# A change to a kernel

A Trainium2 kernel in raw Bass. Each change is traced through the code before it is run; then its result is given, and at the end why.

## The inputs

From the reference program:

~~~python
kernel_name = 'mk_gnn_resnorm_d4_gnn_r8_8f13f9'
~~~

The reference program's inputs, by name, type and shape:

~~~text
x: float32 [1250, 512]
src: int32 [21250]
dst: int32 [21250]
edge_type_32: int32 [21250]
edge_type_8: int32 [21250]
edge_weight: float32 [21250]
edge_weight1: float32 [21250, 1]
node_vec1: float32 [1250, 1]
L0_gnn_basis0: float32 [4, 512, 512]
L0_gnn_comp0: float32 [8, 4]
L0_gnn_bias0: float32 [512]
L0_gnn_loop0: float32 [512, 512]
L0_gnn_basis1: float32 [4, 512, 512]
L0_gnn_comp1: float32 [8, 4]
L0_gnn_bias1: float32 [512]
L0_gnn_loop1: float32 [512, 512]
L1_gnn_bases: float32 [8, 512, 512]
L1_gnn_w_comp: float32 [32, 8]
L1_gnn_h_bias: float32 [512]
L2_gnn_W1: float32 [512, 512]
L2_gnn_b1: float32 [512]
L2_gnn_W2: float32 [512, 512]
L2_gnn_b2: float32 [512]
L3_gnn_f_w1: float32 [64, 16]
L3_gnn_f_b1: float32 [16]
L3_gnn_f_w2: float32 [16, 16]
L3_gnn_f_b2: float32 [16]
L3_gnn_s1_w: float32 [4, 16, 512]
L3_gnn_s1_b: float32 [4, 512]
L3_gnn_b1_w: float32 [4, 16, 512]
L3_gnn_b1_b: float32 [4, 512]
L3_gnn_wq: float32 [4, 512, 512]
L3_gnn_bq: float32 [4, 512]
L3_gnn_wk: float32 [4, 512, 512]
L3_gnn_bk: float32 [4, 512]
L3_gnn_wv: float32 [4, 512, 512]
L3_gnn_bv: float32 [4, 512]
L3_gnn_wo: float32 [4, 512, 512]
L3_gnn_bo: float32 [4, 512]
L3_gnn_s2_w: float32 [4, 16, 512]
L3_gnn_s2_b: float32 [4, 512]
L3_gnn_b2_w: float32 [4, 16, 512]
L3_gnn_b2_b: float32 [4, 512]
L3_gnn_m_w1: float32 [4, 512, 512]
L3_gnn_m_b1: float32 [4, 512]
L3_gnn_m_w2: float32 [4, 512, 512]
L3_gnn_m_b2: float32 [4, 512]
~~~

## The kernel

This version passes the check below. Parts that the changes do not touch are left out, as marked.

~~~python
from dataclasses import dataclass
import concourse.bass as bass
from concourse import mybir
F32R = mybir.dt.float32r
F32, I32, BF16, F16 = mybir.dt.float32, mybir.dt.int32, mybir.dt.bfloat16, mybir.dt.float16
ALU = mybir.AluOpType
ACT = mybir.ActivationFunctionType
AX = mybir.AxisListType
ds = bass.ds
DVE, PE, POOL, ACTE = (mybir.EngineType.DVE, mybir.EngineType.PE, mybir.EngineType.Pool, mybir.EngineType.Activation)
P = 128
N = 1250
NT = -(-N // P)
NP = NT * P
D = 512
KC = D // P
E = 21250
T = -(-E // (4 * P)) * 4
RING, LANDINGS = 16, 8
PAD_DST = NP - 1
HEADS, BLOCKS = 4, 4
DH = D // HEADS
HALF = NT // 2
# ... lines 24 to 30 left out
PER_GROUP = 2
QUERY_GROUPS = NT // PER_GROUP
# ... lines 33 to 45 left out
class Path:
    def __init__(self, shift, unroll):
        self.shift, self.nodes = shift, 1 << shift
        self.windows = NP >> shift
        self.steps = -(-(T + self.windows - 1) // unroll) * unroll
        assert self.steps - T <= self.windows
PATH0, PATH1 = Path(5, 16), Path(4, 4)
CELLS = HIGHS * PATH0.nodes
class Semaphore:
    def __init__(self, nc, name):
        self.sem, self.total = nc.alloc_semaphore(name), 0
class Signal:
    def __init__(self, semaphore, unit):
        self.semaphore, self.unit, self.base, self.n = semaphore, unit, semaphore.total, 0
    def inc(self):
        self.n += 1
        self.semaphore.total += self.unit
        return self.semaphore.sem, self.unit
# ... lines 64 to 67 left out
class Arena:
    def __init__(self, nc):
        self.nc, self.at, self.n = nc, -(-nc.sbuf_base // 64) * 64, 0
        self.end = nc.sbuf_usable_end
# ... lines 72 to 83 left out
        self.at = -(-self.at // 64) * 64
# ... lines 85 to 87 left out
        at = self.at
        loaded = self.new(name, shape)
        self.at = at
        return loaded, self.new(name + "_lo", shape, F32R)
class Chip:
    def __init__(self, nc, A, out):
        self.nc, self.A, self.out = nc, A, out
        self.pe, self.act, self.dve, self.pool, self.sp = nc.tensor, nc.scalar, nc.vector, nc.gpsimd, nc.sync
        self.engines = (self.pe, self.act, self.dve, self.pool, self.sp)
        self.M = Arena(nc)
        self.semaphores = {}
        self.psum = nc.alloc_psum_tensor("banks", [P, 8, 512], F32)
        self.bank = [self.psum[:, b, :] for b in range(8)]
    def event(self, name, unit=1):
        if name not in self.semaphores:
            self.semaphores[name] = Semaphore(self.nc, name)
        return Signal(self.semaphores[name], unit)
    def landed(self, name):
        return self.event(name, 16)
    def rows(self, name):
        return self.nc.dram_tensor(name, (NP, D), F32, kind="Internal").ap()
# ... lines 109 to 118 left out
def prepare(C):
    nc, A, M = C.nc, C.A, C.M
    pe, act, dve, pool, sp = C.engines
    bank = C.bank
    C.ident = M.new("ident", [P, P])
    C.ones = M.new("ones", [P, P])
    C.zero = M.new("zero", [P, 1])
    C.eps = M.new("eps", [P, 1])
    flag = M.new("unsorted", [1, 1], I32)
    C.stat = M.new("ln_stats", [P, HALF, 6])
    C.mv = M.new("ln_mean_var", [P, HALF, 2])
    C.rstd = M.new("ln_rstd", [P, HALF, 1])
    C.big = M.new("big", [P, 1])
    C.after_small = M.align()
    C.window_of_step = {p: M.new("window_of_step", [1, p.steps], I32) for p in (PATH0, PATH1)}
    C.after_constants = M.at
    C.iota = iota = M.new("iota", [P, 2 * P])
    C.src_i = M.new("src_index", [P, T], I32)
    C.by_step = {PATH1: M.new("registers_by_step", [1, PATH1.steps // BATCH, 3, BATCH], I32)}
    C.end_of_window = {PATH1: M.new("end_of_window", [1, PATH1.windows], I32)}
    C.steps_of_tile = {PATH1: M.new("steps_of_tile", [1, T], I32)}
    C.place = {PATH1: M.new("place_in_window", [P, PATH1.steps])}
    C.coef = {"L1": M.new("coef_L1", [P, 8, PATH1.steps])}
    C.after_layer1_edges = M.at
    C.by_step[PATH0] = M.new("registers_by_step", [1, PATH0.steps // BATCH, 3, BATCH], I32)
    C.end_of_window[PATH0] = M.new("end_of_window", [1, PATH0.windows], I32)
    C.steps_of_tile[PATH0] = M.new("steps_of_tile", [1, T], I32)
    C.place[PATH0] = M.new("place_in_window", [P, PATH0.steps])
    C.row_in_window = M.new("row_in_window", [P, PATH0.steps])
    C.src_low = M.new("src_low", [P, PATH0.steps])
    M.align()
    C.first_coefficients = M.at
    C.coef["L0a"] = M.new("coef_L0a", [P, 4, PATH0.steps])
    C.coef["L0b"] = M.new("coef_L0b", [P, 4, PATH0.steps])
    C.kindT = {p: M.new("types_by_step", [P, len(chunks(p.steps)), P], BF16) for p in (PATH0, PATH1)}
    C.weights = {p: M.new("weights", [P, p.steps]) for p in (PATH0, PATH1)}
    C.ident16 = M.new("ident_16bit", [P, P], BF16)
    C.onehot = M.new("relation_onehot", [P, 2, 4 * P])
    shared = C.landed("comp_in"), C.event("relations_numbered")
    of0 = Coefficients(C, PATH0, 8, [(C.coef["L0a"], "L0_gnn_comp0"), (C.coef["L0b"], "L0_gnn_comp1")], (4, 5), (6, 7), *shared)
    C.of_layer1 = Coefficients(C, PATH1, 32, [(C.coef["L1"], "L1_gnn_w_comp")], (4,), (5, 6), *shared)
    of0.begin()
    C.after_edges = M.at
# ... lines 162 to 173 left out
    this, after = (M.new(n, [P, 2, P], I32) for n in ("dst_this", "dst_after"))
# ... lines 175 to 190 left out
    product, taken = C.event("steps_product"), C.event("steps_taken")
    def load_edges(lists, signal):
# ... lines 193 to 197 left out
        for c, rows in chunks(T):
            for before in range(2):
                skip = 1 if before and c == 0 else 0
                sp.dma_start(ends[skip:rows, c, before:before + 1],
                             flat[c * P + skip - before:c * P + rows - before, P - 1:P],
                             allow_slow_non_contiguous=True).then_inc(*signal.inc())
    products = []
# ... lines 205 to 229 left out
    def on_dve_first():
# ... lines 231 to 248 left out
        for c, rows in chunks(T):
            dve.tensor_copy(this_f[0:rows, c, :], this[0:rows, c, :]).then_inc(*compared.inc())
            dve.tensor_copy(after_f[0:rows, c, :], after[0:rows, c, :]).then_inc(*compared.inc())
# ... lines 252 to 270 left out
    space = M.at
    M.at = C.after_edges
    C.G0 = M.new("G", [P, PATH0.windows, D])
    C.after_G = M.at
    M.at += 4 * (RING * D + SELECTORS * P)
    C.counting = CountBuffers(C)
    M.at = space
# ... lines 278 to 316 left out
    def divide_sources():
# ... lines 318 to 324 left out
        for c, rows in chunks(T):
            dve.scalar_tensor_tensor(whole["lows"][0:rows, c, :], high[0:rows, c, :], -float(LOW),
                                     whole["src"][0:rows, c, :], ALU.mult, ALU.add).then_inc(*converted.inc())
            dve.scalar_tensor_tensor(whole["rows"][0:rows, c, :], whole["dst"][0:rows, c, :], float(HIGHS),
                                     high[0:rows, c, :], ALU.mult, ALU.add).then_inc(*converted.inc())
# ... lines 330 to 334 left out
    def take(n):
        p, kind, q = products[n]
        got = bank[n % 4][:, 0:p.steps]
        dve.wait_ge(*product(n + 1))
        if kind == "windows":
            by_batch = got[0:1, :].rearrange("a (b s) -> a b s", s=BATCH)
            dve.tensor_scalar(C.by_step[p][:, :, 0, :], by_batch, float(T - 1), 1.0, ALU.min,
                              ALU.add).then_inc(*keyed.inc())
            dve.tensor_tensor(start[p][:], iota[:, 0:p.steps], got, ALU.subtract).then_inc(*taken.inc())
            dve.wait_ge(*taken(n + 1))
            dve.tensor_scalar(C.window_of_step[p][:], start[p][0:1, :], 1.0, None, ALU.add).then_inc(*keyed.inc())
# ... lines 346 to 352 left out
        elif kind == "ends":
            dve.tensor_tensor(C.end_of_window[p][:], bank[n % 4][0:1, 0:p.windows], iota[0:1, 1:p.windows + 1],
                              ALU.add).then_inc(*taken.inc())
        elif kind == "last":
            dve.tensor_scalar(C.steps_of_tile[p][:], bank[n % 4][0:1, 0:T], 1.0, None, ALU.add).then_inc(*taken.inc())
# ... lines 358 to 365 left out
        elif kind == "rows":
            dve.wait_ge(*keyed.now())
            dve.scalar_tensor_tensor(C.row_in_window[:], start[p][:], -float(HIGHS), got, ALU.mult,
                                     ALU.add).then_inc(*taken.inc())
# ... lines 370 to 373 left out
    def on_dve():
# ... lines 375 to 383 left out
        for p in paths:
            dve.tensor_tensor(key[p][:, :, 0], key[p][:, :, 0], group[:], ALU.add).then_inc(*keyed.inc())
            dve.scalar_tensor_tensor(key[p][:, :, 1], key[p][:, :, 1], -1.0, group[:], ALU.add,
                                     ALU.add).then_inc(*keyed.inc())
        dve.wait_ge(*keyed.now())
        mark_steps(PATH0)
        C.marked = {PATH0: hot.now()}
# ... lines 391 to 393 left out
        C.converted = {PATH0: converted.now()}
# ... lines 395 to 400 left out
        C.marked[PATH1], C.converted[PATH1] = hot.now(), converted.now()
# ... lines 402 to 404 left out
    def multiply(n):
        p, kind, q = products[n]
        if n >= 4:
            pe.wait_ge(*taken(n - 4 + 1))
        if kind in ("windows", "sources"):
            pe.wait_ge(*C.marked[p])
            pe.wait_ge(*C.converted[p])
        halves = range(2) if kind in ("dst", "rows", "lows", "sources") else range(1)
        parts = [(c, rows, h) for c, rows in chunks(T) for h in halves]
        for m, (c, rows, h) in enumerate(parts):
            to, lhs, rhs, first, last = bank[n % 4][:, 0:p.steps], None, None, m == 0, m == len(parts) - 1
            if kind == "windows":
                lhs, rhs = ones16[0:rows, :], hit[p][0:rows, c, 0, :]
            elif kind == "ends":
                to = bank[n % 4][0:1, 0:p.windows]
                lhs, rhs = ones16[0:rows, 0:1], over[p][0:rows, c, :]
            elif kind == "kinds":
                steps = min(P, p.steps - q * P)
                to = bank[n % 4][0:steps, 0:P]
                lhs, rhs = onehot16[p][0:rows, c, q * P:q * P + steps], kind16[p][0:rows, c, :]
            elif kind == "last":
                to, first, last = bank[n % 4][0:1, c * P:c * P + rows], True, True
                lhs, rhs = key[p][0:rows, c, 0:1], C.ident[0:rows, 0:rows]
            elif kind == "sources":
                to, first, last = bank[n % 4][:, c * P:c * P + rows], h == 0, h == 1
                lhs, rhs = parts16["src"][0:rows, c, h, :], C.ident16[0:rows, 0:rows]
            elif kind == "weights":
                lhs, rhs = loaded[weight_of[p]][0:rows, c, :], onehot[p][0:rows, c, :]
            else:
                lhs, rhs = parts16[kind][0:rows, c, h, :], onehot16[p][0:rows, c, :]
            ins = pe.matmul(to, lhs, rhs, start=first, stop=last)
        ins.then_inc(*product.inc())
# ... lines 437 to 445 left out
    pool.wait_ge(*taken(at_product[PATH0, "sources", 0] + 1))
    for engine in (pe, act, pool):
# ... lines 448 to 451 left out
    C.tables_made = [taken.now(), of0.weighed.now(), keyed.now()]
def sort_edges(C, load_edges):
    nc, A, M = C.nc, C.A, C.M
    pe, act, dve, pool, sp = C.engines
# ... lines 456 to 458 left out
    before = M.new("comes_before", [P, piece])
# ... lines 460 to 514 left out
    for engine in C.engines:
        engine.wait_ge(*numbered.now())
        for token in (moved.now(), counting.now(), placed.now()):
# ... lines 518 to 520 left out
    for engine in C.engines:
        engine.wait_ge(*reloaded.now())
class Coefficients:
    def __init__(self, C, path, relations, tables, spread_banks, pick_banks, comp_in, numbered):
        M = C.M
        self.C, self.path, self.relations, self.tables = C, path, relations, tables
        self.spread_banks, self.pick_banks = spread_banks, pick_banks
        self.per = P // relations
        self.groups = -(-path.steps // self.per)
        self.batches = [range(g, min(g + 4, self.groups)) for g in range(0, self.groups, 4)]
        self.nb = sum(out.shape[1] for out, _ in tables)
        self.cols = self.per * self.nb
        self.per_bank = 512 // self.cols
        self.comp = M.new("comp", [P, self.nb])
        self.blocks = M.new("comp_blocks", [P, self.per, self.nb])
        self.step_i, self.step = M.new("step_in_group_int", [P, 1], I32), M.new("step_in_group", [P, 1])
        self.relation = M.new("relation", [P, 1])
        self.comp_in, self.numbered, self.laid = comp_in, numbered, None
    def begin(self):
        C = self.C
        self.spreaded, self.compared = C.event("types_spread"), C.event("types_compared")
        self.picked, self.weighed = C.event("comp_picked"), C.event("coefficients")
    def load(self):
        C, at = self.C, 0
        for out, name in self.tables:
            n = out.shape[1]
            C.sp.dma_start(self.comp[:, at:at + n], C.A[name]).then_inc(*self.comp_in.inc())
            at += n
    def number(self, partition_i, partition):
# ... lines 550 to 555 left out
        dve.scalar_tensor_tensor(self.relation[:], self.step[:], -float(self.relations), partition[:, 0:1], ALU.mult,
                                 ALU.add).then_inc(*self.numbered.inc())
    def block(self):
        C, dve, per, nb = self.C, self.C.dve, self.per, self.nb
# ... lines 560 to 566 left out
    def lay_pickers(self, copy, signal):
        C, groups = self.C, P // self.per
        self.pickers = C.M.new("step_pickers", [P, groups, P], BF16)
        copy(self.pickers[:].rearrange("p g (q r) -> p g q r", r=self.relations),
             C.ident16[:].rearrange("p (g q r) -> p g q r", g=groups, r=1).to_broadcast(
                 [P, groups, self.per, self.relations])).then_inc(*signal.inc())
        self.laid = signal.now()
    def lay(self, copy, signal):
        self.begin()
        self.lay_pickers(copy, signal)
# ... lines 577 to 579 left out
        C, pe = self.C, self.C.pe
# ... lines 581 to 592 left out
        C, dve = self.C, self.C.dve
# ... lines 594 to 600 left out
        C, pe = self.C, self.C.pe
# ... lines 602 to 614 left out
        C, dve, b = self.C, self.C.dve, self.complete(k)
# ... lines 616 to 619 left out
        at = 0
# ... lines 621 to 642 left out
    PACE = 9
    def beside_on_pe(self, s):
        k, at = divmod(s, self.PACE)
# ... lines 646 to 650 left out
        k, at = divmod(s, self.PACE)
# ... lines 652 to 656 left out
BATCH = 4
COUNTED = 255
SELECTORS, AHEAD = 3 * BATCH, 2 * BATCH
SUM_BANKS = 4
def aggregate(C, name, path, nb, rows, G, ready, counting=None, beside=()):
    nc, M, bank, psum = C.nc, C.M, C.bank, C.psum
    pe, act, dve, pool, sp = C.engines
    space, steps, windows, co = M.at, path.steps, path.windows, C.coef[name]
# ... lines 665 to 668 left out
    tiles_landed, multiplied = C.event(f"tiles_landed_{name}"), C.event(f"multiplied_{name}")
# ... lines 670 to 672 left out
    turned, taken = C.event("G_turned"), {act: C.event("G_taken_act"), dve: C.event("G_taken")}
# ... lines 674 to 683 left out
    def gather(t):
# ... lines 685 to 687 left out
        pool.indirect_dma_start(xs[:, (t + 1) % RING, :], None, rows, index).then_inc(*gathered[t % LANDINGS].inc())
# ... lines 689 to 694 left out
    def on_pool():
# ... lines 696 to 698 left out
        for token in ready:
# ... lines 700 to 703 left out
        for first in range(RING, T, BATCH):
            over = [v & COUNTED for v in table(C.steps_of_tile[path][0:1, first - RING:first - RING + BATCH], POOL, 1, steps)]
            for t in range(first, first + BATCH):
                pool.wait_ge(multiplied.semaphore.sem, over[t - first])
# ... lines 708 to 717 left out
    def turn(j):
# ... lines 719 to 724 left out
        for k in range(KC):
# ... lines 726 to 731 left out
            ins.then_inc(*turned.inc())
    def take(n, engine):
        j, k = divmod(n, KC)
        engine.wait_ge(*turned(n + 1))
# ... lines 736 to 745 left out
        banks = [within(v, SUM_BANKS - 1) for v in entries[2 * BATCH:]]
# ... lines 747 to 752 left out
    def on_pe():
        for token in ready:
            pe.wait_ge(*token)
        tiles, rows_of, sums, counts = batch(0)
        for s in range(steps):
# ... lines 758 to 762 left out
            pe.matmul(sums[s % BATCH], sel[:, s % SELECTORS, :], rows_of[s % BATCH], start=False, stop=False,
                      skip_group_check=True).then_inc(*multiplied.inc())
# ... lines 765 to 772 left out
    def on_act():
        for token in ready:
# ... lines 775 to 783 left out
        for w in range(windows):
# ... lines 785 to 787 left out
            act.wait_ge(multiplied.semaphore.sem, over[w % BATCH])
            act.copy(G[:, w, :], psum[:, b, :]).then_inc(*summed.inc())
# ... lines 790 to 802 left out
    def select(s, window):
        at = s % SELECTORS
        if s >= SELECTORS:
            dve.wait_ge(*multiplied(s - SELECTORS + 1))
# ... lines 807 to 815 left out
    def on_dve():
        for token in ready:
# ... lines 818 to 820 left out
        for s in range(steps + AHEAD):
# ... lines 822 to 825 left out
            if s >= AHEAD:
                for work in beside:
# ... lines 828 to 835 left out
    assert multiplied.base == tiles_landed.base == cleared.base == 0
    on_pool()
    on_act()
    on_sp()
    on_pe()
    on_dve()
    M.at = space
    if counting:
        C.count_store = CountStore(C, counting, counted(windows))
    half = HALF * KC
    return Turned([token.now() for token in taken.values()],
                  [taken[e](taker[:half].count(e)) for e in (act, dve) if e in taker[:half]],
                  [multiplied(steps), selected.now()])
@dataclass
class Turned:
    all: list
# ... lines 852 to 893 stand in the diff
        self.stored = C.landed("count_stored")
    def row(self, j):
        sp = self.C.sp
        if j == 0:
            sp.wait_ge(*self.summed)
        sp.dma_start(tile_rows(self.C.count_rows, j), self.count[:, j, :]).then_inc(*self.stored.inc())
def basis_lhs(nb, G, b):
    return lambda k, js: G[:, js[0] * nb:(js[0] + len(js)) * nb, k * P:(k + 1) * P].rearrange(
        "p (j b) n -> p j b n", b=nb)[:, :, b, :]
def plain_lhs(xT):
    return lambda k, js: xT[:, k, js[0] * P:(js[0] + len(js)) * P].rearrange("p (j n) -> p j n", n=P)
class Norm:
    def __init__(self, C):
        self.C = C
        self.chain, self.measured = C.event("ln_chain"), C.event("ln_measured")
        self.rooted, self.normed = C.event("ln_rooted"), C.event("ln_normed")
    def moments(self, tiles):
        C, dve, chain, n = self.C, self.C.dve, self.chain, len(tiles)
# ... lines 912 to 918 left out
        C, dve, chain = self.C, self.C.dve, self.chain
# ... lines 920 to 923 left out
        C, dve = self.C, self.C.dve
# ... lines 925 to 927 left out
        C, act = self.C, self.C.act
# ... lines 929 to 931 left out
        C, dve, n = self.C, self.C.dve, len(tiles)
# ... lines 933 to 938 left out
class TransposeX:
    def __init__(self, C, x, xT, at):
        self.C, self.x, self.xT, self.at = C, x, xT, at
        self.later = at + 3 * KC + 2
        self.x_in = C.landed("x_in")
        self.turned, self.by_act, self.by_dve = C.event("x_turned"), C.event("xT_act"), C.event("xT_dve")
    def tiles(self, part):
        return range(part * HALF, (part + 1) * HALF)
    def load(self, part):
        C, sp = self.C, self.C.sp
        if part == 0:
            C.count_stored = C.count_store.stored.now()
            sp.wait_ge(*C.count_stored)
        rows = slice(part * HALF * P, (part + 1) * HALF * P)
        sp.dma_start(self.x[:, part * HALF:(part + 1) * HALF, :],
                     C.A["x"][rows, :].rearrange("(j p) d -> p j d", p=P)).then_inc(*self.x_in.inc())
    def on_pe(self, part, free=()):
        C, pe = self.C, self.C.pe
        pe.wait_ge(*self.x_in(part + 1))
        for token in free:
            pe.wait_ge(*token)
        for j in self.tiles(part):
# ... lines 961 to 964 left out
            ins.then_inc(*self.turned.inc())
    def moved(self, j):
        return self.xT[:, :, j * P:(j + 1) * P], self.C.bank[5 + j % 3][:].rearrange("p (k n) -> p k n", k=KC)
    def on_act(self, part):
        act = self.C.act
        for j in self.tiles(part):
            if j % 2 == 0:
                act.wait_ge(*self.turned(j + 1))
                act.copy(*self.moved(j)).then_inc(*self.by_act.inc())
        act.wait_ge(*self.by_act(((part + 1) * HALF + 1) // 2))
        act.wait_ge(*self.by_dve((part + 1) * HALF // 2))
    def on_dve(self, part):
        C, dve = self.C, self.C.dve
        if part == 0:
            dve.wait_ge(*C.count_stored)
        for j in self.tiles(part):
            if j % 2:
                dve.wait_ge(*self.turned(j + 1))
                dve.tensor_copy(*self.moved(j)).then_inc(*self.by_dve.inc())
class Hidden:
    def __init__(self, C, h, hT, rows):
        self.C, self.h, self.hT, self.rows = C, h, hT, rows
        self.relued = C.event("relued"), C.event("hidden")
        self.turned = C.event("tile_turned")
        self.by_act, self.by_dve = C.event("turned_by_act"), C.event("turned_by_dve")
        self.stored = [C.landed(f"tile{s}_stored") for s in range(HALF)]
    def done(self):
        return [self.by_act.now(), self.by_dve.now()]
# ... lines 993 to 1003 left out
        sp = self.C.sp
# ... lines 1005 to 1007 left out
    def turn(self, j):
        C, pe = self.C, self.C.pe
# ... lines 1010 to 1015 left out
        ins.then_inc(*self.turned.inc())
# ... lines 1017 to 1024 left out
    def wait_for_slot(self, engine, j):
        if j >= HALF:
            engine.wait_ge(*self.stored[j % HALF](1))
            engine.wait_ge(*self.turned(j - HALF + 1))
    def on_act(self, half):
        C, act = self.C, self.C.act
# ... lines 1031 to 1034 left out
        for j in self.tiles(half, 1):
            act.wait_ge(*self.turned(j + 1))
            act.copy(*self.moved(j)).then_inc(*self.by_act.inc())
# ... lines 1038 to 1043 left out
    def on_dve(self, half):
        C, dve = self.C, self.C.dve
# ... lines 1046 to 1050 left out
        for j in self.tiles(half, 0):
            dve.wait_ge(*self.turned(j + 1))
            dve.tensor_copy(*self.moved(j)).then_inc(*self.by_dve.inc())
class ResidualNorm:
    def __init__(self, C, tile, rows, loads=None):
        self.C, self.tile, self.rows, self.loads = C, tile, rows, loads
        self.added = C.event("residual_added")
        self.ln = Norm(C)
        self.stored = [C.landed(f"tile{j}_stored") for j in range(HALF)]
        self.tile_in = [C.landed(f"tile{j}_in") for j in range(HALF)]
    def wait_for_bank(self, j):
        self.C.pe.wait_ge(*self.added(j + 1))
    def beside_tile(self, j):
        pass
    def load(self, half):
        sp = self.C.sp
        if half:
            sp.wait_ge(*self.half_read)
        for j in range(half * HALF, (half + 1) * HALF):
            sp.dma_start(self.tile(j), tile_rows(self.loads, j)).then_inc(*self.tile_in[j % HALF].inc())
    def on_sp_first(self):
        if self.loads is not None:
            self.load(0)
    def on_sp(self, half):
        if self.loads is not None and half == 0:
            self.load(1)
# ... lines 1077 to 1092 left out
    def between_on_dve(self, o):
        if o == 1:
            self.add(0)
        if 2 <= o < HALF + 2:
            self.ln.moment(o - 2, self.tile(o - 2))
        if o == HALF + 1:
            self.ln.add_eps(HALF)
        if o == HALF + 3:
            self.ln.norm([self.tile(j) for j in range(HALF)], 1)
    def add(self, half):
        C, dve = self.C, self.C.dve
        dve.wait_ge(*self.summed(half + 1))
        for j in range(half * HALF, (half + 1) * HALF):
            if self.loads is not None:
                dve.wait_ge(*self.tile_in[j % HALF](half + 1))
            dve.tensor_tensor(self.tile(j), C.bank[j % HALF][:], self.tile(j), ALU.add).then_inc(*self.added.inc())
        dve.wait_ge(*self.added.now())
    def on_dve(self, half):
        tiles = [self.tile(j) for j in range(half * HALF, (half + 1) * HALF)]
# ... lines 1112 to 1118 stand in the diff
    weight_parts = M.new("weight_parts", [P, 2, 2, D], F32R)
    lhs_parts = M.new("lhs_parts", [P, 2, 2, HALF, P], F32R)
    brow = M.new("bias_row", [BIAS_ROWS, D])
    brow_parts = M.new("bias_row_parts", [BIAS_ROWS, D], F32R)
    ones = M.new("ones_rounded", [BIAS_ROWS, P], F32R)
    ready = turned.all + ready
    steps = [(half, m, k) for half in range(2) for m in range(len(products)) for k in range(KC)]
    middle = len(steps) // 2
    chunk_in = [C.landed(f"chunk{r}_in") for r in range(4)]
    bias_in = C.landed("bias_rows_in")
    lhs_hi, lhs_lo = C.event("lhs_hi"), C.event("lhs_lo")
    weight_hi, weight_lo = C.event("weight_hi"), C.event("weight_lo")
    rounded_by_pool, rounded_by_dve = C.event("G_zero_pool"), C.event("node_grid")
    multiplied, summed = C.event("product"), C.event("half_summed")
    epilogue.summed = summed if bias is not None else lambda half: multiplied(half * middle)
    epilogue.half_read = lhs_lo(middle)
    if other:
        other.half_read, other.weight_lo = lhs_lo(middle), weight_lo
    def on_sp():
        for token in turned.steps_over:
            sp.wait_ge(*token)
        for n, (half, m, k) in enumerate(steps):
            if n == 4:
                for token in ready:
                    sp.wait_ge(*token)
                epilogue.on_sp_first()
            if n == middle + 4:
                epilogue.on_sp(0)
            if extra and 4 <= n < 4 + NT:
                C.count_store.row(n - 4)
            if extra and n in (extra.at - 1, extra.later - 8):
                extra.load(int(n >= extra.at))
            if other and n >= middle:
                other.on_sp(n - middle)
            if n >= 4:
                sp.wait_ge(*weight_lo(n - 4 + 1))
            sp.dma_start(ring[:, n % 4, :], products[m][1][k * P:(k + 1) * P, :]).then_inc(*chunk_in[n % 4].inc())
# ... lines 1156 to 1161 stand in the diff
            act.wait_ge(*token)
        for n, (half, m, k) in enumerate(steps):
            if extra and n in (extra.at, extra.later):
                extra.on_act(int(n > extra.at))
            if n > middle:
                epilogue.between_on_act(n - middle)
            if other and n >= middle:
                other.on_act(n - middle)
            if n < FIRST_STEPS:
                continue
            lhs = products[m][0](k, range(half * HALF, (half + 1) * HALF))
            act.wait_ge(*multiplied(n - 2 + 1))
            act.copy(lhs_parts[:, n % 2, 0], lhs).then_inc(*lhs_hi.inc())
            act.wait_ge(*chunk_in[n % 4](n // 4 + 1))
            act.copy(weight_parts[:, n % 2, 0, :], ring[:, n % 4, :]).then_inc(*weight_hi.inc())
        if not other:
            epilogue.on_act(1)
    def on_dve():
        for token in turned.steps_over + turned.half:
            dve.wait_ge(*token)
        for n in range(FIRST_STEPS):
            lhs = products[steps[n][1]][0](steps[n][2], range(HALF))
# ... lines 1184 to 1187 left out
        for token in ready:
            dve.wait_ge(*token)
        for n, (half, m, k) in enumerate(steps):
            if n < FIRST_STEPS:
                continue
            if extra and n in (extra.at, extra.later):
                extra.on_dve(int(n > extra.at))
            if n > middle:
                epilogue.between_on_dve(n - middle)
            if other and n >= middle:
                other.on_dve(n - middle)
            lhs = products[m][0](k, range(half * HALF, (half + 1) * HALF))
# ... lines 1200 to 1202 left out
        if not other:
            epilogue.on_dve(1)
# ... lines 1205 to 1226 left out
        for token in turned.steps_over:
# ... lines 1228 to 1231 left out
        for token in ready:
# ... lines 1233 to 1239 left out
    def on_pe():
        for n, (half, m, k) in enumerate(steps):
# ... lines 1242 to 1250 left out
            for j in range(HALF):
# ... lines 1252 to 1254 left out
                if n == middle:
                    epilogue.wait_for_bank(j)
                ins = split_matmul(pe, bank[j][:], [lhs_parts[:, s, q, j, :] for q in range(2)],
                                   [weight_parts[:, s, q, :] for q in range(2)], m == 0 and k == 0,
                                   bias is None and n % middle == middle - 1)
                if j == HALF - 1:
                    ins.then_inc(*multiplied.inc())
                if n == middle:
                    epilogue.beside_tile(j)
            if n % middle == middle - 1:
                if bias is not None:
# ... lines 1266 to 1269 left out
                epilogue.on_pe(half)
# ... lines 1271 to 1275 left out
    return [multiplied.now(), summed.now()]
class CountBuffers:
    def __init__(self, C):
        M = C.M
        self.sources = M.new("onehot_src", [P, SELECTORS, LOW], BF16)
        self.rows = M.new("onehot_row", [P, SELECTORS, CELLS], BF16)
        self.numbers = M.new("low_numbers_16bit", [P, CELLS], F16)
        self.count = M.new("count", [P, NT, NP])
        self.numbered = C.event("low_numbered")
def layers_0_1(C):
    nc, A, M = C.nc, C.A, C.M
    pe, act, dve, pool, sp = C.engines
    hidden_rows, x1_rows = C.rows("hidden_rows"), C.rows("x1_rows")
    C.x1_rows = x1_rows
    C.count_rows = nc.dram_tensor("count_rows", (NP, NP), F32, kind="Internal").ap()
    G, after_G, counting = C.G0, C.after_G, C.counting
    tail = (M.end - 4 * (2 * NT * D + 2 * D)) // 64 * 64
    M.at = after_G
    turned = aggregate(C, "L0a", PATH0, 4, A["x"], G, C.tables_made, counting)
    M.at = tail
    x = M.new("x", [P, NT, D])
    xT = M.new("xT", [P, KC, NP])
    assert M.at <= M.end
    M.at = tail - 4 * HALF * D
    h = M.new("h", [P, HALF, D])
    M.at = after_G
# ... lines 1302 to 1313 stand in the diff
    M.at = C.after_layer1_edges
    G = M.new("G1", [P, PATH1.windows, D])
    keep1 = M.at
    ready = multiplied + [residual.ln.normed.now()] + [s.now() for s in residual.stored]
    turned = aggregate(C, "L1", PATH1, 8, x1_rows, G, ready)
    M.at = C.after_small
    C.x_place = M.at
    C.x = x = M.new("x_L2", [P, NT, D])
    C.condT, C.condR = M.new_split("condT", [STACKED, NP])
    C.count = M.new("count_by_src", [P, NT, NP])
    C.keep2 = M.at
    C.rows_place = (M.end - 64 - 4 * (2 * N + 2 * NT * 4 * P)) // 64 * 64
    condition = Conditioning(C)
    assert M.at <= C.keep2
    M.at = C.keep2
    C.W2 = M.new("weights2", [P, 2, KC, D])
    assert M.at <= C.after_layer1_edges + 4 * D * PATH1.windows // 2
    M.at = keep1
    C.layer1_norm = residual = ResidualNorm(C, lambda j: x[:, j, :], None, x1_rows)
    products = [(basis_lhs(8, G, b), A["L1_gnn_bases"][b]) for b in range(8)]
    C.layer1_done = transform(C, products, A["L1_gnn_h_bias"], turned, [], residual, other=condition)
    C.conditioned = condition.chain.now()
class Conditioning:
    def __init__(self, C):
        self.C = C
        M = C.M
        M.at = C.x_place + 4 * NT * D + 4 * NP
        self.ang = M.new("angle", [2 * FREQ, NP])
        self.turn = M.new("turn", [2 * FREQ, NP])
        self.emb = M.new("embT", [2 * FREQ, NP])
        self.kf = M.new("k_float", [2 * FREQ, 1])
        self.ki = M.new("k_int", [2 * FREQ, 1], I32)
        self.quarter = M.new("quarter", [2 * FREQ, 1])
        self.fw1 = M.new("f_w1", [2 * FREQ, COND])
        self.fw2 = M.new("f_w2", [COND, COND])
        self.fb = M.new("f_b", [COND, 2])
        self.hid = M.new("cond_hidden", [COND, NP])
        self.sig = M.new("cond_sigmoid", [COND, NP])
        self.cond_hi = M.new("condT_hi", [STACKED, NP], F32R)
        self.cond_in, self.stacked = C.landed("cond_in"), C.landed("cond_stacked")
        self.numbered, self.chain, self.angled = C.event("numbered"), C.event("cond_chain"), C.event("cond_angled")
        self.embedded, self.projected = C.event("cond_embedded"), C.event("cond_projected")
        self.biased, self.gated, self.halved = C.event("cond_biased"), C.event("cond_gated"), C.event("cond_hi")
        C.w2_in = C.landed("weights_in")
    def on_sp(self, o):
        C, sp, A = self.C, self.C.sp, self.C.A
        if o == 4:
# ... lines 1361 to 1364 left out
            sp.dma_start(self.fw1[:], A["L3_gnn_f_w1"]).then_inc(*self.cond_in.inc())
            sp.dma_start(self.fw2[:], A["L3_gnn_f_w2"]).then_inc(*self.cond_in.inc())
            for m, name in enumerate(("L3_gnn_f_b1", "L3_gnn_f_b2")):
                sp.dma_start(self.fb[:, m:m + 1], A[name].rearrange("(c a) -> c a", a=1)).then_inc(*self.cond_in.inc())
# ... lines 1369 to 1372 left out
        if o == 27:
            for m, name in enumerate(("L2_gnn_W1", "L2_gnn_W2")):
                sp.dma_start(C.W2[:, m, :, :], A[name].rearrange("(k p) d -> p k d", p=P)).then_inc(*C.w2_in.inc())
# ... lines 1376 to 1384 left out
    def project(self, m):
        C, pe = self.C, self.C.pe
        weight, of = ((self.fw1, self.emb), (self.fw2, self.hid))[m]
# ... lines 1388 to 1396 left out
    def bias(self, m):
        C, act = self.C, self.C.act
        act.wait_ge(*self.projected(m + 1))
        to = (self.hid, C.condT)[m]
        for n, (c, width) in enumerate(SPANS):
            ins = act.activation(to[0:COND, c:c + width], C.bank[5 + n][0:COND, 0:width], ACT.Identity,
                                 bias=self.fb[:, m:m + 1])
        ins.then_inc(*self.biased.inc())
    def on_act(self, o):
# ... lines 1406 to 1416 left out
        if o == 26:
            act.wait_ge(*self.stacked(2))
            act.copy(self.cond_hi[:], C.condT[:]).then_inc(*self.halved.inc())
    def on_dve(self, o):
# ... lines 1421 to 1431 left out
        if o == 5:
            dve.wait_ge(*self.cond_in(5))
            dve.wait_ge(*chain.now())
            dve.tensor_scalar(ang[:], ang[:], self.kf[:], self.quarter[:], ALU.mult, ALU.add).then_inc(*chain.inc())
        if o == 6:
            dve.wait_ge(*chain.now())
            dve.tensor_scalar(turn[:], ang[:], magic, None, ALU.add).then_inc(*chain.inc())
# ... lines 1439 to 1444 left out
        if o == 14:
            dve.wait_ge(*self.embedded(2))
            dve.tensor_scalar(sig[:], sig[:], 1.0, None, ALU.add).then_inc(*chain.inc())
# ... lines 1448 to 1461 left out
def layer_2(C):
    nc, A, M, bank, x, count, norm = C.nc, C.A, C.M, C.bank, C.x, C.count, C.layer1_norm
# ... lines 1464 to 1466 left out
    xT = M.new("xT_L2", [P, 2, KC, P])
# ... lines 1468 to 1478 left out
    by_w1, added = C.event("rows_multiplied"), C.event("w_added")
# ... lines 1480 to 1483 left out
    def on_sp():
        for token in C.layer1_done:
            sp.wait_ge(*token)
        for m, name in enumerate(("L2_gnn_b1", "L2_gnn_b2")):
            sp.dma_start(biases[:, m, :], broadcast(A[name], D)).then_inc(*bias_in.inc())
# ... lines 1489 to 1491 left out
    def turn_x(i):
# ... lines 1493 to 1498 left out
    def multiply(i, m, banks, done, taken):
        if i >= 2:
            pe.wait_ge(*taken(i - 2 + 1))
        for k in range(KC):
            ins = pe.matmul(bank[banks[i % 2]][:], xT[:, i % 2, k, :], C.W2[:, m, k, :], start=k == 0, stop=k == KC - 1)
        ins.then_inc(*done.inc())
# ... lines 1505 to 1509 left out
    def on_pe():
        for token in C.layer1_done:
            pe.wait_ge(*token)
        for i in range(NT + 1):
# ... lines 1514 to 1517 left out
            if 1 <= i <= NT:
                pe.wait_ge(*xT_act(i))
                multiply(i - 1, 1, (7, 0), by_w2, z_taken)
                if i == 1:
                    pe.wait_ge(*norm.added(NT))
                multiply(i - 1, 0, (1, 2), by_w1, added)
        sum_degrees()
    def on_act():
        for token in C.layer1_done:
            act.wait_ge(*token)
        for i in range(NT + 1):
            if i < NT:
# ... lines 1530 to 1532 left out
                act.copy(xT[:, i % 2], bank[5 + i % 2][:].rearrange("p (k n) -> p k n", k=KC)).then_inc(*xT_act.inc())
            if 1 <= i <= NT:
                act.wait_ge(*by_w2(i))
                act.copy(z[:, i - 1, :], bank[(7, 0)[(i - 1) % 2]][:]).then_inc(*z_taken.inc())
            if i == 1:
                norm.on_act(1)
    def add_count(i):
# ... lines 1540 to 1542 left out
        if i:
            dve.tensor_tensor(partial[:], partial[:] if i > 1 else count[:, 0, :], count[:, i, :],
                              ALU.add).then_inc(*summed.inc())
    def add(i):
        dve.wait_ge(*by_w1(i + 1))
        dve.tensor_tensor(x[:, i, :], x[:, i, :], bank[1 + i % 2][:], ALU.add).then_inc(*added.inc())
        dve.wait_ge(*added.now())
        dve.tensor_tensor(x[:, i, :], x[:, i, :], biases[:, 0, :], ALU.add).then_inc(*degree.inc())
    def on_dve():
        norm.on_dve(1)
        dve.wait_ge(*bias_in(2))
        dve.tensor_tensor(biases[:, 0, :], biases[:, 0, :], biases[:, 1, :], ALU.add).then_inc(*degree.inc())
# ... lines 1555 to 1567 left out
def layer_3(C):
    nc, A, M, bank, x, count = C.nc, C.A, C.M, C.bank, C.x, C.count
# ... lines 1570 to 1611 left out
    bias_rows = M.new("bias_rows", [P, D])
# ... lines 1613 to 1651 left out
    turned, moved, attended = C.event("columns_turned"), C.event("probT_moved"), C.event("attended")
    left = C.event("attnT_left")
    biased, lhs_hi, lhs_lo = C.event("x_biased"), C.event("lhs_hi"), C.event("product_lhs_lo")
    product, added = C.event("product"), C.event("residual_added")
    hidden, relued = C.event("hidden"), C.event("relued")
# ... lines 1657 to 1665 left out
    def split_weights(src, hi, lo, signal):
        pool.tensor_copy(hi, src).then_inc(*rounded.inc())
        pool.wait_ge(*rounded.now())
        pool.tensor_tensor(lo, src, hi.bitcast(F32), ALU.subtract).then_inc(*signal.inc())
# ... lines 1670 to 1675 left out
    def load_modulation(a):
        i, stage = divmod(a, 2)
        sp.wait_ge(*mod_cleared(a + 1))
        for m, n in enumerate((("s1", "b1"), ("s2", "b2"))[stage]):
            for to in STACK:
                sp.dma_start(mod_raw[to:to + COND, m, :], A[f"L3_gnn_{n}_w"][i:i + 1, :, :].rearrange(
                    "a c d -> (a c) d")).then_inc(*modulation_in.inc())
                sp.dma_start(mod_raw[to + COND:to + COND + 1, m, :], A[f"L3_gnn_{n}_b"][i:i + 1, :]).then_inc(
# ... lines 1684 to 1722 left out
    def root_tile(s, j):
        act.wait_ge(*measured(s * NT + j + 1))
        act.activation(rstds[:, j, :], means[:, j, 1:2], ACT.Sqrt, bias=C.eps[:]).then_inc(*rooted.inc())
    def norm_tile(s, j):
# ... lines 1727 to 1730 left out
        act.activation(xn[j % 2] if s < LAST else normed_x[:, j, :], x[:, j, :], ACT.Identity,
                       bias=shifts[:, j, :], scale=rstds[:, j, :]).then_inc(*normed.inc())
    def round_tile(s, j):
        act.wait_ge(*y_turned(s * NT + j + 1))
        act.copy(yT_new[0][:, :, j * P:(j + 1) * P], turned_tile(j)).then_inc(*y_hi.inc())
# ... lines 1736 to 1745 left out
    def modulate(s, j):
# ... lines 1747 to 1751 left out
        dve.scalar_tensor_tensor(y[:, r, :], bank[2 + 2 * r][:], 1.0, xn[r], ALU.add, ALU.mult).then_inc(*modulated.inc())
        dve.wait_ge(*modulated.now())
        dve.tensor_tensor(y[:, r, :], y[:, r, :], bank[3 + 2 * r][:], ALU.add).then_inc(*modulated.inc())
# ... lines 1755 to 1763 left out
    def mask_on_act(j):
        if 1 <= j <= NT:
# ... lines 1766 to 1769 left out
            act.activation(missing_columns(b), count_columns(b), ACT.Relu, bias=C.big[:], scale=-NEG).then_inc(*unseen.inc())
# ... lines 1771 to 1783 left out
    def join_first():
# ... lines 1785 to 1800 left out
        def on_act():
            for j in range(NT + 1):
                if j < NT:
                    act.wait_ge(*measured2(j + 1))
                    act.activation(rstds2[:, j, :], means2[:, j, 1:2], ACT.Sqrt, bias=C.eps[:]).then_inc(*rooted2.inc())
# ... lines 1806 to 1820 left out
        def on_dve():
            for j in range(NT + 1):
                if j < NT:
                    dve.wait_ge(*gathered(j + 1))
                    dve.scalar_tensor_tensor(x[:, j, :], bank[j % 2][:], C.rdeg[:, j:j + 1], x[:, j, :], ALU.mult,
                                             ALU.add).then_inc(*scaled.inc())
# ... lines 1827 to 1911 left out
    def multiply_tile(s, j):
# ... lines 1913 to 1917 left out
        else:
            pe.wait_ge(*added(p + j - 2 + 1))
# ... lines 1920 to 1923 left out
        ins.then_inc(*product.inc())
    def part_lhs(s, j):
        i, p = (s - 1) // 2, (s - 1) * NT
        if j >= 2:
            act.wait_ge(*product(p + j - 2 + 1))
# ... lines 1929 to 1932 left out
        act.copy(lhs_parts[:, j % 2, 0], attnT[:, :, j * P:(j + 1) * P]).then_inc(*lhs_hi.inc())
    def add_tile(s, j):
        dve.wait_ge(*product((s - 1) * NT + j + 1))
        dve.tensor_tensor(x[:, j, :], x[:, j, :], bank[j % 2][:], ALU.add).then_inc(*added.inc())
        dve.wait_ge(*added.now())
# ... lines 1938 to 2011 left out
    def project_on_act(m, span, to, nth):
        c, width = span
        act.wait_ge(*queries_keys(nth))
        act.activation(qk[m, 0][:, c:c + width], bank[to][:, 0:width], ACT.Identity,
                       bias=hb[:, m:m + 1]).then_inc(*qk_hi.inc())
# ... lines 2017 to 2049 left out
    def attention(i):
# ... lines 2051 to 2081 left out
        def values_of(h, group, a, b):
            head = i * HEADS + h
            G = head * QUERY_GROUPS + group
# ... lines 2085 to 2141 left out
        def moves(h, t):
            G, at = (i * HEADS + h) * QUERY_GROUPS + t // PER_GROUP, t % PER_GROUP
# ... lines 2144 to 2148 left out
        def move(h, t):
            head = i * HEADS + h
            G, at = head * QUERY_GROUPS + t // PER_GROUP, t % PER_GROUP
# ... lines 2152 to 2166 left out
        def spread_sums(h, group):
            G = (i * HEADS + h) * QUERY_GROUPS + group
# ... lines 2169 to 2210 left out
        def leave(h, group):
            G = (i * HEADS + h) * QUERY_GROUPS + group
# ... lines 2213 to 2257 left out
        def on_sp():
            end = HEADS * (i + 1)
# ... lines 2260 to 2294 left out
    def multiply_hidden(i):
# ... lines 2296 to 2313 left out
        def on_act():
            act.wait_ge(*bias_in(2 * (i + 1)))
            act.wait_ge(*lhs_lo(g))
            for u, (m, o) in enumerate(hidden_tiles):
                c, width = SEEN[m]
                act.wait_ge(*hidden(first + u + 1))
                act.activation(attnT[:, o, c:c + width], bank[u % 4][:, 0:width], ACT.Relu,
                               bias=mb[:, o:o + 1]).then_inc(*relued.inc())
# ... lines 2322 to 2405 left out
def kernel(**inputs):
# ... lines 2407 to 2426 left out
    A = {n: nc.dram_tensor(f"in_{n}", a.shape, mybir.dt.from_np(a.dtype), kind="ExternalInput").ap()
# ... lines 2428 to 2432 left out
~~~

## The check

Each version is built for the chip and then run in the instruction-level simulator with its race detector on. The run must end, and the outputs must be finite and agree with the reference within bounds. A version can fail by a data race, a semaphore race, a deadlock, NaN or inf, wrong values, a read of memory that it has not written, or a refusal by the build. The simulator fills memory that was never written with NaN and refuses most reads of bytes that still belong to an earlier tile. The race detector takes semaphore waits and drains, with what follows from them, as order. Queue order serves between TensorE's matmuls and transposes, except in the row-tile case below; on another engine it does not order a compute instruction's write after an earlier compute instruction's read, whatever the distance. It also counts as data races, when nothing orders them, two engines on one PSUM bank and 32-partition quadrant, reads included; two matmuls from different row tiles of one tiling mode into one bank and quadrant; and two Pool instructions in which different Q7 cores both read or both write the same 16 partitions, the cores being counted from each operand's start partition. A wait on an engine's compute instruction covers its earlier compute instructions. Most reads of SBUF or PSUM bytes last written under another tensor's name are refused, padding included.

## Change 1, to the kernel above

~~~diff
--- before.py
+++ after.py
@@ -852,42 +852,70 @@
     half: list
     steps_over: list
 class OwnProduct:
-    PACE, FIRST = 15, 4
-    def __init__(self, C, end, x, hT, weight, bias, ready):
-        self.C, self.end, self.x, self.hT, self.source, self.bias, self.ready = C, end, x, hT, weight, bias, ready
-        self.loop_in = C.landed("weights_in")
-        self.multiplied, self.added = C.event("product"), C.event("residual_added")
-    def lay(self, copy, signal):
-        C, sp = self.C, self.C.sp
+    AHEAD_BANKS = (5, 6, 7)
+    SOONER = len(AHEAD_BANKS)
+    PACE, FIRST, ADDED_BY = 18, 24, 8
+    def __init__(self, C, at, end, x, hT, weight, bias):
+        self.C, self.x, self.hT, self.source, self.bias = C, x, hT, weight, bias
+        space = C.M.at
+        C.M.at = self.at = at
         self.weight = C.M.new("loop_weight", [P, KC, D])
-        assert C.M.at <= self.end
-        space, C.M.at = C.M.at, C.first_coefficients
+        self.after = C.M.at
+        assert C.M.at <= end
+        C.M.at = C.first_coefficients
         self.bias_rows = C.M.new("loop_bias", [P, D])
         assert 4 * D <= 4 * 4 * PATH0.steps
         C.M.at = space
-        for token in self.ready:
-            sp.wait_ge(*token)
+        self.loop_in = C.landed("weights_in")
+    def load(self):
+        sp = self.C.sp
         sp.dma_start(self.weight[:], self.source.rearrange("(k p) d -> p k d", p=P)).then_inc(*self.loop_in.inc())
         sp.dma_start(self.bias_rows[:], broadcast(self.bias, D)).then_inc(*self.loop_in.inc())
+    def lay(self, copy, signal):
+        assert self.C.M.at <= self.at
+        self.C.M.at = self.after
     def over(self):
         return self.added(2 * NT)
+    def multiply(self, i, k, bank):
+        ins = self.C.pe.matmul(bank[:], self.hT[:, k, i * P:(i + 1) * P], self.weight[:, k, :], start=k == 0,
+                               stop=k == KC - 1)
+        if k == KC - 1:
+            ins.then_inc(*self.multiplied.inc())
+    def ahead_on_pe(self, turned):
+        C, pe = self.C, self.C.pe
+        self.multiplied, self.added = C.event("product"), C.event("residual_added")
+        pe.wait_ge(*self.loop_in(2))
+        for token in turned:
+            pe.wait_ge(*token)
+        for i, b in enumerate(self.AHEAD_BANKS):
+            for k in range(KC):
+                self.multiply(i, k, C.bank[b])
     def beside_on_pe(self, s):
         C, pe = self.C, self.C.pe
+        if s == self.ADDED_BY:
+            pe.wait_ge(*self.added(self.SOONER))
         i, k = divmod(s - self.FIRST, self.PACE)
-        if 0 <= i < NT and k < KC:
+        i += self.SOONER
+        if self.SOONER <= i < NT and k < KC:
             if k == 0:
-                pe.wait_ge(*(self.added(2 * i) if i else self.loop_in(2)))
-            ins = pe.matmul(C.bank[7][:], self.hT[:, k, i * P:(i + 1) * P], self.weight[:, k, :], start=k == 0,
-                            stop=k == KC - 1)
-            if k == KC - 1:
-                ins.then_inc(*self.multiplied.inc())
+                pe.wait_ge(*self.added(2 * i))
+            self.multiply(i, k, C.bank[7])
+    def add(self, i, other):
+        self.C.dve.tensor_tensor(self.x[:, i, :], self.x[:, i, :], other, ALU.add).then_inc(*self.added.inc())
     def beside_on_dve(self, s):
-        dve = self.C.dve
+        C, dve = self.C, self.C.dve
+        if s < self.SOONER:
+            dve.wait_ge(*self.multiplied(s + 1))
+            self.add(s, C.bank[self.AHEAD_BANKS[s]][:])
+        elif s < 2 * self.SOONER:
+            i = s - self.SOONER
+            dve.wait_ge(*self.added(i + 1))
+            self.add(i, self.bias_rows[:])
         i, k = divmod(s - self.FIRST, self.PACE)
-        if 0 <= i < NT and k in (5, 7):
+        i += self.SOONER
+        if self.SOONER <= i < NT and k in (5, 7):
             dve.wait_ge(*(self.multiplied(i + 1) if k == 5 else self.added.now()))
-            dve.tensor_tensor(self.x[:, i, :], self.x[:, i, :], self.C.bank[7][:] if k == 5 else self.bias_rows[:],
-                              ALU.add).then_inc(*self.added.inc())
+            self.add(i, C.bank[7][:] if k == 5 else self.bias_rows[:])
 class CountStore:
     def __init__(self, C, counting, summed):
         self.C, self.count, self.summed = C, counting.count, summed
@@ -1112,7 +1140,7 @@
         self.add(half)
         self.ln.moments(tiles)
         self.ln.norm(tiles, half + 1)
-def transform(C, products, bias, turned, ready, epilogue, extra=None, other=None):
+def transform(C, products, bias, turned, ready, epilogue, extra=None, other=None, following=None):
     M, bank = C.M, C.bank
     pe, act, dve, pool, sp = C.engines
     ring = M.new("weight_ring", [P, 4, D])
@@ -1156,6 +1184,8 @@
             if n == FIRST_STEPS and bias is not None:
                 for row in (0, BIAS_ROWS - 1):
                     sp.dma_start(brow[row:row + 1, :], bias.rearrange("(a d) -> a d", a=1)).then_inc(*bias_in.inc())
+        if following:
+            following.load()
         epilogue.on_sp(1)
     def on_act():
         for token in ready:
@@ -1302,12 +1332,14 @@
     products = [(basis_lhs(4, G, b), A["L0_gnn_basis0"][b]) for b in range(4)]
     hidden = Hidden(C, h, xT, hidden_rows)
     turn_x = TransposeX(C, x, xT, 4 * KC)
-    multiplied = transform(C, products + [(plain_lhs(xT), A["L0_gnn_loop0"])], A["L0_gnn_bias0"], turned, [], hidden, turn_x)
+    own = OwnProduct(C, after_G + 4 * (RING * D + SELECTORS * P), tail - 4 * HALF * D, x, xT, A["L0_gnn_loop1"], A["L0_gnn_bias1"])
+    multiplied = transform(C, products + [(plain_lhs(xT), A["L0_gnn_loop0"])], A["L0_gnn_bias0"], turned, [], hidden, turn_x,
+                           following=own)
     assert M.at <= tail
     M.at = after_G
     ready = multiplied + hidden.done() + [stored.now() for stored in hidden.stored]
-    own = OwnProduct(C, tail, x, xT, A["L0_gnn_loop1"], A["L0_gnn_bias1"], ready)
-    turned = aggregate(C, "L0b", PATH0, 4, hidden_rows, G, ready, beside=(C.of_layer1, own))
+    own.ahead_on_pe(hidden.done())
+    turned = aggregate(C, "L0b", PATH0, 4, hidden_rows, G, ready, beside=(own, C.of_layer1))
     products = [(basis_lhs(4, G, b), A["L0_gnn_basis1"][b]) for b in range(4)]
     residual = ResidualNorm(C, lambda j: x[:, j, :], x1_rows)
     multiplied = transform(C, products, None, turned, [own.added.now()], residual)
~~~

### Trace

1. The hunks in order.
- `OwnProduct` gets a fixed address `at`. `__init__` allocates `loop_weight` [128,4,512] there, and `loop_bias` at `C.first_coefficients`.
- `load()` issues two DMAs on SP. `lay` now only checks and moves `M.at`.
- `ahead_on_pe` multiplies tiles 0..2 into banks 5, 6 and 7 before the aggregation.
- `beside_on_pe` and `beside_on_dve` finish tiles 0..2 at s=0..5 and do tiles 3..9 from s=24 at pace 18, in bank 7.
- `transform` takes `following`, and SP calls `following.load()` after its loop.
- `layers_0_1` builds `own` before the first transform and swaps `beside` to `(own, C.of_layer1)`.

2. Constants: NT=10, KC=4, HALF=5, T=168. PATH0 has 40 windows and 208 steps (207 rounded up to 16). PATH1 has 80 windows and 248 steps.

3. Does `loop_weight` collide with the first transform's buffers? `at` is `after_G` + 4·(16·512+12·128) = `after_G`+38912. The transform starts at `after_G`: ring 8192, `weight_parts` 8192, `lhs_parts` 10240, and at most 2048+2048+512 for the bias parts, 31232 in all. That ends below 38912, so there is no overlap.

4. Does it overwrite live count buffers? `CountBuffers` begins at the same offset, so the 8192 bytes cover `onehot_src` and what follows it. SP waits `turned.steps_over` (`multiplied(steps), selected.now()`) first. `count_store.row(0)` then waits `self.summed`, and `extra.load(0)` at n=15 waits `count_stored`. `load()` comes after n=39, so the one-hots and the count are finished with. `loop_bias` lies over `coef_L0a` (2048 of 3328 bytes), whose last printed readers are the L0a selectors, covered by `selected.now()`.

5. Does the space suffice? The new assertion needs `after_G`+47104 ≤ tail−10240, that is `after_G`+57344 ≤ tail. The old one was `after_G`+38912+8192 (pickers: 32·128·2)+8192 = 55296 ≤ tail. The new demand is 2048 bytes stricter.

6. In bytes, the constants up to `big` come to about 1280. Then window tables 1824, iota 1024, src 672, PATH1 tables 2976+320+672+992, and `coef_L1` 7936 reach 17696. PATH0 tables 2496+160+672+3·832 reach 23520, aligned to 23552. Coefs 6656, kinds 1024, weights 1824, ident16 256 and onehot 4096 reach 37408, and the coefficient objects reach about 38200. G0 adds 81920, so `after_G` is about 120120 past the base.

7. With tail = end−45056, the new test needs an end of about 222520. The old test needs about 220472. The passing code's `CountBuffers` needs 120120+38912+51200 plus the one-hots. LOW and HIGHS are left out; at LOW=128 and HIGHS=10 these are 3072+7680+640, giving about 221624. The physical end is 229376. The margin over what is already proved is then under 1 KiB, while up to about 6.8 KiB may be free. `sbuf_usable_end` is not printed. The Trainium skill's SBUF page, with its 16 KiB reserve, would give 212992, which this kernel already exceeds, so a smaller reserve must hold here. The fit is likely, not proved.

8. Does `lay` run with `M.at <= self.at`? `xs` and `sel` take 32768+6144 = 38912 from `after_G`, the same sum. The swap runs `own.lay` first, then the pickers go at `self.after`. With the old order the pickers would have broken the assertion. The lines that call `lay` are left out.

9. The pickers now sit at `after_G`+47104..55296 and may overlap `h` (tail−10240 on). `h` is read by the stores and the turns; `ready` holds `hidden.done()` and every `stored`. The `copy` that lays them is in left-out lines. If its engine has waited `ready`, as the printed loops of PE, Pool, ACT and DVE do, the overlap is ordered.

10. Ahead products: `pe.wait_ge(*self.loop_in(2))` asks for 32, and two DMAs add 16 each. `loop_in` is created before the transform; no printed L0 line uses "weights_in" otherwise, and `w2_in` is created later with its own base. Then PE waits `hidden.done()`, which covers all writes of hT and all earlier ACT and DVE reads of the turning banks. Banks 5 to 7 are therefore free.

11. `multiplied` is made by `C.event("product")` after the first transform, so its base follows that transform's counts. Ahead products give 1..3. DVE at s=0,1,2 waits 1, 2, 3 and reads banks 5, 6, 7, raising `added` to 1..3. At s=3,4,5 it waits `added(1..3)` and adds bias, raising it to 6. PE's `loop_in` wait also orders the bias rows for DVE through `multiplied`.

12. Middle and last trips: tile 3 at s=24 waits `added(6)`; k=0..3 at s=24..27; DVE at s=29 waits `multiplied(4)`, and at s=31 waits `added`=7 and makes 8. Tile 4 at s=42 waits 8. Tile 9 begins at 24+6·18=132 and its last add is at s=139, below 208. The total is 6+14=20, as `over()` expects. `ResidualNorm` creates its signal afterwards, from base 20.

13. Do `of_layer1`'s picks in banks 5 and 6 overwrite tiles 0 or 1 before DVE reads them? At s=8 PE does `pe.wait_ge(*self.added(self.SOONER))`, ahead of `of_layer1` in the new order. Spread uses bank 4 only. The step of the first pick is left out; with PACE 9, one at s=8 is guarded, an earlier one would not be by this line. Later picks and bank 7's reuse are guarded.

14. Can this deadlock? DVE's beside index lags by AHEAD=8, so own s=2 runs at DVE step 10. `select` first waits on PE's count at step 12, for `multiplied_L0b` 1, which PE gives at its step 0. PE at s=8 needs only DVE step 10, so no cycle closes.

15. The new operands are legal: full 128-partition fp32 matmuls into single banks with `start=k == 0`, and DVE adds with one PSUM input. `load()` has no wait, so SP proceeds to `epilogue.on_sp(1)`.

16. No printed line gives a fault. The riskiest new access is bank 5 or 6 between the ahead products and the first pick, closed by the s=8 wait provided the pick is not earlier. Next come the tight assertion on `h` and the unseen caller of `lay`. A pass is the likelier result.

Verdict before the run: it passes the check (chance of passing: 75 in 100).

### Result

The version passed the check. It also gave the right result on a Trainium2 chip.

## Why change 1 passed

A near version failed with a data race:

~~~text
PsumBankConflict: PSUM bank conflict (core 0): DVE READ(banks) and the earlier PE WRITE(banks) both use PSUM bank 5, partitions 0-31, and nothing orders them: the earlier instruction is PE instruction #1342 and engine DVE is only synchronized with PE instructions through #1338.
Prior Instruction I-20051 :  PE Matmult out=[dt.float32@banks_set+2560:[[4096, 128], [1, 512]]] in=[dt.float32@loop_weight_113_18701_set+1536:[[2048, 128], [1, 512]], dt.float32@xT_111_18699_set+3840:[[5120, 128], [1, 128]]] start_tensor_calc=False stop_tensor_calc=True tile_size=(128, 128) tile_position=(0, 0)  update:S[product]++1
[cut]
~~~

From that version to this one:

~~~diff
--- before.py
+++ after.py
@@ -868,5 +868,4 @@
         C.M.at = space
         self.loop_in = C.landed("weights_in")
-        self.multiplied, self.added = C.event("product"), C.event("residual_added")
     def load(self):
         sp = self.C.sp
@@ -885,4 +884,5 @@
     def ahead_on_pe(self, turned):
         C, pe = self.C, self.C.pe
+        self.multiplied, self.added = C.event("product"), C.event("residual_added")
         pe.wait_ge(*self.loop_in(2))
         for token in turned:
~~~

The tightest place is the count behind DVE's first read of banks 5, 6 and 7. `Signal.__init__` freezes `semaphore.total` as its `base`, and the name "product" is shared: `transform` also does `multiplied, summed = C.event("product"), C.event("half_summed")` and raises it once per step, 40 times in the first transform (2 halves, 5 products, 4 chunks).

In this version `ahead_on_pe` runs after that transform and creates the signals there: `self.multiplied, self.added = C.event("product"), C.event("residual_added")`. The base therefore includes those 40, and `dve.wait_ge(*self.multiplied(s + 1))` can be met only by the ahead matmuls. The rule comes from the code: a signal must be taken after the other increments on its semaphore that come before its own.

In the near version the line stood in `__init__`, and `own` is built before `transform`. The base was then 40 short, so the transform's own increments already met the wait for tile 0. The message fits: DVE's read of bank 5 is ordered only through PE #1338, while the matmul #1342, four later and updating `S[product]`, is the last chunk of tile 0. The PSUM page asks for a semaphore guard by bank and quadrant; the stale wait gave none. Afterwards `pe.wait_ge(*self.added(self.SOONER))` holds back later bank use.

The trace in hindsight. The forecast was right. Step 11 decided it: it notes that `multiplied` is made after the first transform, so its base follows that transform's counts; the near version broke exactly this. Step 16 named bank 5 or 6 against the first pick as riskiest, whereas the shown failure was the earlier read of bank 5 by DVE; step 11 closed that read, and step 13 closed the pick only provided that it does not come before s=8. Step 7's fit was an estimate: LOW, HIGHS and `sbuf_usable_end` are not printed; the successful build settles that doubt. Steps 8 and 9 rested on the unseen caller of `lay`, and step 13 on the unseen step of the first pick; the run reports no conflict there.

To carry over. When an object with counted signals is built earlier than before, check that each signal on a shared semaphore name is still created after the other user's increments, because its base is frozen at creation.
